# Reordering of the attention item pipeline across ScalarE, TensorE and VectorE, with a two-slot `d` buffer and new waits on the shared PSUM bank

A Trainium2 kernel in raw Bass, reviewed for correctness before it was run.

## The reference

~~~python
import numpy as np
import jax
import jax.numpy as jnp
def _softmax(x, axis=-1):
    return jax.nn.softmax(x, axis=axis)
def _gelu(x):
    return jax.nn.gelu(x, approximate=True)
def _silu(x):
    return jax.nn.silu(x)
def _sigmoid(x):
    return jax.nn.sigmoid(x)
def _layernorm(x, axis=-1, eps=1e-05):
    m = jnp.mean(x, axis=axis, keepdims=True)
    v = jnp.var(x, axis=axis, keepdims=True)
    return (x - m) / jnp.sqrt(v + eps)
def _scatter_add(tgt, idx, src, axis=0):
    return tgt.at[idx].add(src)
def _segment_sum(src, seg, n):
    return jax.ops.segment_sum(src, seg, n)
kernel_name = 'mk_seq_postln_d1_jaxref_r8_d09523'
def setup_inputs(seed: int=0):
    np.random.seed(seed)
    _w = jnp.asarray
    def _L0_attn_setup():
        import jax, jax.numpy as jnp
        import numpy as np
        DEPTH, DIM, DFF, VOCAB = (4, 64, 256, 512)
        EPS = 1e-05
        def layernorm(x, w, b):
            mu = jnp.mean(x, axis=-1, keepdims=True)
            var = jnp.mean((x - mu) ** 2, axis=-1, keepdims=True)
            return (x - mu) * jax.lax.rsqrt(var + EPS) * w + b
        def sconv(x, phazor_c, last_conv_c):
            B, L, D = x.shape
            r = jnp.abs(phazor_c)
            p = jnp.tanh(r) * jnp.exp(1j * jnp.angle(phazor_c))
            prog = p[None, :] ** jnp.arange(L, dtype=jnp.float32)[:, None]
            filt_fft = jnp.fft.fft(prog, n=2 * L, axis=0)
            x_fft = jnp.fft.fft(x.astype(jnp.complex64), n=2 * L, axis=1)
            conv = jnp.fft.ifft(filt_fft[None] * x_fft, axis=1)[:, :L]
            conv = conv + last_conv_c[None, None, :] * prog[None] * p[None, None, :]
            return conv.real.astype(x.dtype)
        def _forward(x, Win, bin, ln1_w, ln1_b, phz_re, phz_im, lc_re, lc_im, sc_lin, ln2_w, ln2_b, W1, b1, W2, b2, lnl_w, lnl_b, Wout, bout):
            h = jnp.einsum('blv,dv->bld', x, Win) + bin
            def body(h, p):
                l1w, l1b, pr, pi, lr, li, scl, l2w, l2b, w1, b1_, w2, b2_ = p
                y = jax.nn.silu(layernorm(h, l1w, l1b))
                y = sconv(y, pr + 1j * pi, lr + 1j * li)
                h = h + y * scl
                y = layernorm(h, l2w, l2b)
                y = jax.nn.silu(jnp.einsum('bld,fd->blf', y, w1) + b1_)
                y = jnp.einsum('blf,df->bld', y, w2) + b2_
                return (h + y, None)
            xs = (ln1_w, ln1_b, phz_re, phz_im, lc_re, lc_im, sc_lin, ln2_w, ln2_b, W1, b1, W2, b2)
            h, _ = jax.lax.scan(body, h, xs)
            h = layernorm(h, lnl_w, lnl_b)
            return jnp.einsum('bld,vd->blv', h, Wout) + bout
        key = jax.random.key(seed)
        ks = jax.random.split(key, 20)
        f32 = jnp.float32
        inp = {}
        inp['x'] = jax.random.normal(ks[0], (2, 512, VOCAB), dtype=f32)
        inp['Win'] = jax.random.normal(ks[1], (DIM, VOCAB), dtype=f32) * VOCAB ** (-0.5)
        inp['bin'] = jnp.zeros((DIM,), f32)
        inp['ln1_w'] = jnp.ones((DEPTH, DIM), f32)
        inp['ln1_b'] = jnp.zeros((DEPTH, DIM), f32)
        ang = 2 * np.pi * jnp.arange(DIM, dtype=f32) / DIM
        mag = jnp.abs(jax.random.normal(ks[2], (DEPTH, DIM), dtype=f32))
        inp['phz_re'] = mag * jnp.cos(ang)[None]
        inp['phz_im'] = mag * jnp.sin(ang)[None]
        inp['lc_re'] = jax.random.normal(ks[3], (DEPTH, DIM), dtype=f32)
        inp['lc_im'] = jax.random.normal(ks[4], (DEPTH, DIM), dtype=f32)
        inp['sc_lin'] = jnp.ones((DEPTH, DIM), f32)
        inp['ln2_w'] = jnp.ones((DEPTH, DIM), f32)
        inp['ln2_b'] = jnp.zeros((DEPTH, DIM), f32)
        inp['W1'] = jax.random.normal(ks[5], (DEPTH, DFF, DIM), dtype=f32) * DIM ** (-0.5)
        inp['b1'] = jnp.zeros((DEPTH, DFF), f32)
        inp['W2'] = jax.random.normal(ks[6], (DEPTH, DIM, DFF), dtype=f32) * DFF ** (-0.5)
        inp['b2'] = jnp.zeros((DEPTH, DIM), f32)
        inp['lnl_w'] = jnp.ones((DIM,), f32)
        inp['lnl_b'] = jnp.zeros((DIM,), f32)
        inp['Wout'] = jax.random.normal(ks[7], (VOCAB, DIM), dtype=f32) * DIM ** (-0.5)
        inp['bout'] = jnp.zeros((VOCAB,), f32)
        return inp
    _L0_attn_in = _L0_attn_setup()
    def _L0_ffn_setup():
        import jax, jax.numpy as jnp
        import numpy as np
        H = 512
        I = 1376
        CS = 8
        CB = 8192
        def _dequant(codebook, idx):
            return codebook[idx].reshape(idx.shape[0], -1)
        key = jax.random.key(seed)
        k0, k1, k2, k3, k4 = jax.random.split(key, 5)
        x = jax.random.normal(k0, (4, 256, H), dtype=jnp.float32)
        codebook = jax.random.normal(k1, (CB, CS), dtype=jnp.float32)
        idx_gate = jax.random.randint(k2, (I, H // CS), 0, CB, dtype=jnp.int32)
        idx_up = jax.random.randint(k3, (I, H // CS), 0, CB, dtype=jnp.int32)
        idx_down = jax.random.randint(k4, (H, I // CS), 0, CB, dtype=jnp.int32)
        return {'x': x, 'codebook': codebook, 'idx_gate': idx_gate, 'idx_up': idx_up, 'idx_down': idx_down}
    _L0_ffn_in = _L0_ffn_setup()
    _d = {'L0_attn_x': _L0_attn_in['x'], 'L0_attn_Win': _L0_attn_in['Win'], 'L0_attn_bin': _L0_attn_in['bin'], 'L0_attn_ln1_w': _L0_attn_in['ln1_w'], 'L0_attn_ln1_b': _L0_attn_in['ln1_b'], 'L0_attn_phz_re': _L0_attn_in['phz_re'], 'L0_attn_phz_im': _L0_attn_in['phz_im'], 'L0_attn_lc_re': _L0_attn_in['lc_re'], 'L0_attn_lc_im': _L0_attn_in['lc_im'], 'L0_attn_sc_lin': _L0_attn_in['sc_lin'], 'L0_attn_ln2_w': _L0_attn_in['ln2_w'], 'L0_attn_ln2_b': _L0_attn_in['ln2_b'], 'L0_attn_W1': _L0_attn_in['W1'], 'L0_attn_b1': _L0_attn_in['b1'], 'L0_attn_W2': _L0_attn_in['W2'], 'L0_attn_b2': _L0_attn_in['b2'], 'L0_attn_lnl_w': _L0_attn_in['lnl_w'], 'L0_attn_lnl_b': _L0_attn_in['lnl_b'], 'L0_attn_Wout': _L0_attn_in['Wout'], 'L0_attn_bout': _L0_attn_in['bout'], 'L0_ffn_codebook': _L0_ffn_in['codebook'], 'L0_ffn_idx_gate': _L0_ffn_in['idx_gate'], 'L0_ffn_idx_up': _L0_ffn_in['idx_up'], 'L0_ffn_idx_down': _L0_ffn_in['idx_down']}
    _x0 = _d['L0_attn_x']
    _d['L0_attn_x'] = jax.random.normal(jax.random.fold_in(jax.random.key(seed), 1), (1, 2048, 512), dtype=_x0.dtype)
    del _x0
    return _d
def reference(L0_attn_x, L0_attn_Win, L0_attn_bin, L0_attn_ln1_w, L0_attn_ln1_b, L0_attn_phz_re, L0_attn_phz_im, L0_attn_lc_re, L0_attn_lc_im, L0_attn_sc_lin, L0_attn_ln2_w, L0_attn_ln2_b, L0_attn_W1, L0_attn_b1, L0_attn_W2, L0_attn_b2, L0_attn_lnl_w, L0_attn_lnl_b, L0_attn_Wout, L0_attn_bout, L0_ffn_codebook, L0_ffn_idx_gate, L0_ffn_idx_up, L0_ffn_idx_down):
    def _L0_attn_ref(x, Win, bin, ln1_w, ln1_b, phz_re, phz_im, lc_re, lc_im, sc_lin, ln2_w, ln2_b, W1, b1, W2, b2, lnl_w, lnl_b, Wout, bout):
        import jax, jax.numpy as jnp
        import numpy as np
        DEPTH, DIM, DFF, VOCAB = (4, 64, 256, 512)
        EPS = 1e-05
        def layernorm(x, w, b):
            mu = jnp.mean(x, axis=-1, keepdims=True)
            var = jnp.mean((x - mu) ** 2, axis=-1, keepdims=True)
            return (x - mu) * jax.lax.rsqrt(var + EPS) * w + b
        def sconv(x, phazor_c, last_conv_c):
            B, L, D = x.shape
            r = jnp.abs(phazor_c)
            p = jnp.tanh(r) * jnp.exp(1j * jnp.angle(phazor_c))
            prog = p[None, :] ** jnp.arange(L, dtype=jnp.float32)[:, None]
            filt_fft = jnp.fft.fft(prog, n=2 * L, axis=0)
            x_fft = jnp.fft.fft(x.astype(jnp.complex64), n=2 * L, axis=1)
            conv = jnp.fft.ifft(filt_fft[None] * x_fft, axis=1)[:, :L]
            conv = conv + last_conv_c[None, None, :] * prog[None] * p[None, None, :]
            return conv.real.astype(x.dtype)
        def _forward(x, Win, bin, ln1_w, ln1_b, phz_re, phz_im, lc_re, lc_im, sc_lin, ln2_w, ln2_b, W1, b1, W2, b2, lnl_w, lnl_b, Wout, bout):
            h = jnp.einsum('blv,dv->bld', x, Win) + bin
            def body(h, p):
                l1w, l1b, pr, pi, lr, li, scl, l2w, l2b, w1, b1_, w2, b2_ = p
                y = jax.nn.silu(layernorm(h, l1w, l1b))
                y = sconv(y, pr + 1j * pi, lr + 1j * li)
                h = h + y * scl
                y = layernorm(h, l2w, l2b)
                y = jax.nn.silu(jnp.einsum('bld,fd->blf', y, w1) + b1_)
                y = jnp.einsum('blf,df->bld', y, w2) + b2_
                return (h + y, None)
            xs = (ln1_w, ln1_b, phz_re, phz_im, lc_re, lc_im, sc_lin, ln2_w, ln2_b, W1, b1, W2, b2)
            h, _ = jax.lax.scan(body, h, xs)
            h = layernorm(h, lnl_w, lnl_b)
            return jnp.einsum('bld,vd->blv', h, Wout) + bout
        return _forward(x, Win, bin, ln1_w, ln1_b, phz_re, phz_im, lc_re, lc_im, sc_lin, ln2_w, ln2_b, W1, b1, W2, b2, lnl_w, lnl_b, Wout, bout)
    def _L0_ffn_ref(x, codebook, idx_gate, idx_up, idx_down):
        import jax, jax.numpy as jnp
        import numpy as np
        H = 512
        I = 1376
        CS = 8
        CB = 8192
        def _dequant(codebook, idx):
            return codebook[idx].reshape(idx.shape[0], -1)
        Wg = _dequant(codebook, idx_gate)
        Wu = _dequant(codebook, idx_up)
        Wd = _dequant(codebook, idx_down)
        g = jnp.einsum('bsh,ih->bsi', x, Wg)
        u = jnp.einsum('bsh,ih->bsi', x, Wu)
        h = jax.nn.silu(g) * u
        return jnp.einsum('bsi,hi->bsh', h, Wd)
    x = L0_attn_x
    x = _layernorm(x + _L0_attn_ref(x, L0_attn_Win, L0_attn_bin, L0_attn_ln1_w, L0_attn_ln1_b, L0_attn_phz_re, L0_attn_phz_im, L0_attn_lc_re, L0_attn_lc_im, L0_attn_sc_lin, L0_attn_ln2_w, L0_attn_ln2_b, L0_attn_W1, L0_attn_b1, L0_attn_W2, L0_attn_b2, L0_attn_lnl_w, L0_attn_lnl_b, L0_attn_Wout, L0_attn_bout), axis=-1)
    x = _layernorm(x + _L0_ffn_ref(x, L0_ffn_codebook, L0_ffn_idx_gate, L0_ffn_idx_up, L0_ffn_idx_down), axis=-1)
    return x
_drawn_inputs = setup_inputs
def setup_inputs(seed=0):
    import zlib
    import numpy as np
    out = dict(_drawn_inputs(seed))
    spreads = {'L0_attn_bin': (0.0, 0.1),
     'L0_attn_ln1_w': (1.0, 0.2),
     'L0_attn_ln1_b': (0.0, 0.1),
     'L0_attn_sc_lin': (1.0, 0.2),
     'L0_attn_ln2_w': (1.0, 0.2),
     'L0_attn_ln2_b': (0.0, 0.1),
     'L0_attn_b1': (0.0, 0.1),
     'L0_attn_b2': (0.0, 0.1),
     'L0_attn_lnl_w': (1.0, 0.2),
     'L0_attn_lnl_b': (0.0, 0.1),
     'L0_attn_bout': (0.0, 0.1)}
    factors = {'L0_attn_lc_re': 6.355, 'L0_attn_lc_im': 4.905}
    for name, (base, spread) in spreads.items():
        noise = np.random.default_rng([zlib.crc32(name.encode()), seed]).standard_normal(out[name].shape)
        drawn = base * np.exp(spread * noise) if base else spread * noise
        out[name] = jnp.asarray(drawn.astype(out[name].dtype))
    for name, factor in factors.items():
        out[name] = (out[name] * factor).astype(out[name].dtype)
    return out
~~~

## The kernel before

This version passed the check below.

Parts that the change does not touch are left out, as marked.

~~~python
from contextlib import ExitStack
import numpy as np
import concourse.bass as bass
from concourse import mybir
F32 = mybir.dt.float32
F32R = mybir.dt.float32r
I32 = mybir.dt.int32
U16 = mybir.dt.uint16
ALU = mybir.AluOpType
ACT = mybir.ActivationFunctionType
P = 128
EPS = 1e-5
TINY = 1e-30
LN1_W, LN1_B, SC_LIN, LN2_W, LN2_B, B2, PHZ_RE, PHZ_IM, LC_RE, LC_IM, B1 = range(11)
PER_LAYER = 12
COS_C, SIN_C, DECAY, STATE0, B1P, B2C = 12, 13, 14, 15, 16, 18
LAYER_COLS = 19
def build(nc, a, out):
    L, D = a["L0_attn_ln1_w"].shape
    T, V = a["L0_attn_x"].shape[1:]
    FF = a["L0_attn_W1"].shape[1]
    CB, CS = a["L0_ffn_codebook"].shape
    INNER = a["L0_ffn_idx_gate"].shape[0]
    C = 512
    NC = T // C
    NT = T // P
    TPC = C // P
    KT = V // P
    FK = FF // P
    FULL = INNER // P
    REST = INNER - FULL * P
    TILES = FULL + 1
    JG = V // CS
    JD = P // CS
    JP = 2 * JG
    QUADS = JP // 4
    UNIT = QUADS // 2
    TURNS, PARTS = 4, 4
    BOTH = (0, 5)
    POOLED = sorted([2 * k + 1 for k in range(FULL)] + [2 * k for k in BOTH])
    UP_AFTER = (0, 0, 4, 7, 13, 17, 20, 24, 25, 26, 30, 33)
# ... lines 42 to 45 left out
    ORDER = [(unit, turn, part) for unit in range(2 * TILES) for turn in turns_of(unit) for part in range(PARTS)]
    ALL_QUADS = len(ORDER)
    LOW = 512
    LT = LOW // P
    HIGH = CB // LOW
    NL = L * PER_LAYER
    LNL_W, LNL_B, BIN, ROWS = NL, NL + 1, NL + 2, NL + 3
    ITEMS = L * NC
    WRING = 4
    BCS = 5
    RING = 3
    UPS = 2
    LEAD = 4
    IRING = RING + 1
    SUB = 32
    CHOSEN = 5
    EARLY = 8
    AHEAD_QUADS = sum(unit < 2 for unit, _, _ in ORDER) + LEAD
    ODD_SHARES = 5
    FIRST_SHARES = 9
    AHEAD_STEPS = range(9, 17)
    TURN_DOWN = (4, 3)
    TURN_LAST = 20
    REFILL = 12
    FIRST_DOWN = 13
    def shares_of(k):
        return FIRST_SHARES if k == 0 else ODD_SHARES if k % 2 and k < FULL - 1 else len(quads_of(k)) // NC
    def chunk_at(k, slot):
        c, share = divmod(slot, shares_of(k))
        return c + (1 if k == 0 else 0), share
    def last_of(k):
        return NC + 1 if k % 2 and k < FULL - 1 else NC
    def turn_slot(k):
        return TURN_LAST if k == FULL - 1 else TURN_DOWN[k % 2]
    def quads_in(t):
        slots = AHEAD_QUADS - EARLY
        return range(EARLY + -(-t * slots // ITEMS), EARLY + -(-(t + 1) * slots // ITEMS))
    def cand_of(quad):
        return quad % 3 if quad < AHEAD_QUADS else (quad - AHEAD_QUADS) % 3
    def cand_freed_by(quad):
        return max((q for q in range(quad) if cand_of(q) == cand_of(quad)), default=-1)
    def quads_of(k):
        first, last = (min(ALL_QUADS, sum(unit < 2 * n + 2 for unit, _, _ in ORDER) + LEAD) for n in (k, k + 1))
        return range(first, last)
    def unit_of(quad):
# ... lines 91 to 99 left out
    def rows_in(unit):
        return P if unit // 2 < FULL else REST
    def width(quad):
        return rows_in(unit_of(quad))
# ... lines 104 to 108 left out
    parts = nc.dram_tensor("index_parts", (FULL, QUADS, 2, 4, P), U16).ap()
    parts_rest = nc.dram_tensor("index_parts_rest", (QUADS, 2, 4, REST), U16).ap()
    with ctx:
        def sb(name, shape, dt=F32, where=ctx):
            return where.enter_context(nc.sbuf_tensor(name, shape, dt))
        def sem(name):
            return ctx.enter_context(nc.semaphore(name))
        bank = [ctx.enter_context(nc.psum_tensor(f"bank{i}", [P, 512], F32)) for i in range(5)]
        cand = [ctx.enter_context(nc.psum_tensor(f"cand{i}", [P, 512], F32)) for i in range(3)]
# ... lines 118 to 137 left out
        with setup_ctx, attn_ctx:
            def st(name, shape, dt=F32):
                return sb(name, shape, dt, setup_ctx)
            def at(name, shape, dt=F32):
                return sb(name, shape, dt, attn_ctx)
            xt = [st(f"xt{b}", [P, KT, C]) for b in range(2)]
            idx_high = st("idx_high", [P, TILES, JP])
            idx_low = st("idx_low", [P, TILES, JP])
            book_in = st("book_in", [P, HIGH, LT, CS])
            iota_low = st("iota_low", [P, LT], I32)
            iota_m = st("iota_m", [P, 1], I32)
            parts_t = [st(f"parts_t{b}", [JP, 2, P], U16) for b in range(3)]
            rows = st("rows", [ROWS, P])
            cosp = st("cosp", [P, L, 10])
            sinp = st("sinp", [P, L, 10])
            small = st("small", [P, 12, L])
            sgn = st("sgn", [P, 1])
            perm = st("perm", [P, P])
            turn_a = st("turn_a", [P, L, P])
            w1_in = st("w1_in", [P, L * FK, D])
            w2_in = st("w2_in", [D, L, FF])
            win_in = st("win_in", [D, V])
            wout_in = st("wout_in", [P, KT, D])
            wint = st("wint", [P, KT, P])
            bout_row = st("bout_row", [1, V])
            w1t = at("w1t", [P, L, P])
            w2t = at("w2t", [P, L, FK, P])
            turn = at("turn", [P, L, P])
            mix = at("mix", [P, L, P])
            tab = at("tab", [P, L, C])
            work = at("work", [P, 13, C])
            h = at("h", [P, T])
            state = at("state", [P, 1])
            woutt = at("woutt", [D + 1, V])
            cols = at("cols", [P, L, LAYER_COLS])
            stats_in = at("stats_in", [P, NT, 6])
            last_cols = at("last_cols", [P, 4])
            mean_p = at("mean_p", [P, P])
            centre = at("centre", [P, P])
        sq1, rs1, xn, y, u, g, d = (work[:, n, :] for n in range(7))
        sq2 = [work[:, 7 + b, :] for b in range(2)]
        rs2, g2 = work[:, 9, :], work[:, 10, :]
        ff = work[:, 11:13, :]
        hn = [work[0:D + 1, 3 + b, :] for b in range(2)]
        tmp, tabq = work[:, 5:9, :], work[:, 9:13, :]
        stats_out = chosen[0][:, 0:6 * NT].rearrange("p (t s) -> p t s", s=6)
        high_i, low_i = (b[:, :, :].bitcast(I32) for b in (idx_high, idx_low))
        raw = work[:, 1:4, :].rearrange("p n c -> p (n c)")[:, 0:TILES * JP].rearrange("p (k j) -> p k j", k=TILES).bitcast(I32)
        x1t_hi, x1t_lo = [], []
        for c in range(NC):
            x1t_hi.append(sb(f"x1t_hi{c}", [P, KT, C], F32R))
            x1t_lo.append(sb(f"x1t_lo{c}", [P, KT, C], F32R))
        act_hi = sb("act_hi", [P, 2, T], F32R)
        act_lo = sb("act_lo", [P, 2, T], F32R)
        wd = [sb(f"wd{b}", [P, 2, V], F32R) for b in range(2)]
        prod = sb("prod", [P, 2, C])
        act_rest = [b[:, :, :].rearrange("p q n -> p (q n)") for b in one_hot]
        wd_rest = x1t_hi[0][:, 0:2, :]
        def act_of(k):
            return (act_hi[:, k % 2, :], act_lo[:, k % 2, :]) if k < FULL else act_rest
        def wd_of(k):
            return wd[k % 2] if k < FULL else wd_rest
        sem_names = """consts_made masks_made iotas_made eps_made means_made centre_made
            first_index_in index_in index_down_in index_up_kept idx_cleared first_split idx_split rows_in x_in0 x_in1 x_in2 x_in3 w_in bout_in book_in
            parts_turned parts_kept parts_out0 parts_out1 parts_out2 turned_x x_kept turned_w w_kept rows_turned cols_made sums_made b1_made bout_sum bout_made
            h_sum h_begun phase_sqrt phase_tanh q_made mag_made link layer_made book_made
            sq1_made var1 rs1_made normed1 silu_made turned_back scanned damped rotated state_kept mixed h_mid
            sq2_made var2 rs2_made normed2 spread ff_made ff_back h_made hn_made
            attn_out x_added stats_made aggregated rstd_made shift_made x1_made x1_turned x1_hi x1_lo
            bc_in0 bc_in1 bc_in2 bc_in3 bc_in4 one_hot_made candidates chosen_made summed picked_hi picked_lo
# ... lines 208 to 210 left out
        ROW_DMAS = 10 + FK + 3
        block = ctx.enter_context(nc.Block())
        @block.sync
        def _(sp):
# ... lines 215 to 217 left out
            def spread_parts(quad):
# ... lines 219 to 222 left out
                if quad >= BCS:
                    sp.wait_ge(s["chosen_made"], quad - BCS + 1)
                whole = parts[n] if n < FULL else parts_rest
                src = whole[slot:slot + 1].rearrange("o m j p -> o (m j p)").to_broadcast([P, 8 * nw])
                sp.dma_start(bc[quad % BCS][:, 0:8 * nw], src).then_inc(s[f"bc_in{quad % BCS}"], 16)
            def parts_out(k):
                sp.wait_ge(s["parts_kept"], k + 1)
                whole, nw = (parts[k], P) if k < FULL else (parts_rest, REST)
                for m in range(2):
                    sp.dma_start(whole[:, m, :, :], parts_t[k % 3][:, m, 0:nw]).then_inc(s[f"parts_out{k % 3}"], 16)
            def refill(k):
                columns = JD if k < FULL else REST // CS
                done = k - IRING
                sp.wait_ge(s[f"down_in{done % RING}"], 16 * KT * JD * (done // RING + 1))
# ... lines 237 to 281 left out
        def _(pool):
# ... lines 283 to 304 left out
            def gather_up(n):
                pool.wait_ge(s["index_up_kept"], 2 if POOLED[n] >= 2 else 1)
                if n >= UPS:
                    pool.wait_ge(s["summed"], rounds_through(POOLED[n - UPS]))
# ... lines 309 to 330 left out
        def _(act):
# ... lines 332 to 369 left out
            def square1(i):
                if i < NC:
                    act.wait_ge(s["h_begun"], i + 1)
                else:
                    act.wait_ge(s["h_made"], i - NC + 1)
                if i:
                    act.wait_ge(s["var1"], i)
                c = i % NC
                act.activation(sq1, h[:, c * C:(c + 1) * C], ACT.Square).then_inc(s["sq1_made"], 1)
            keep_parts(0, bank[0])
            keep_x(0, bank[1])
# ... lines 381 to 415 left out
            def square2(i):
                c = i % NC
                act.wait_ge(s["h_mid"], i + 1)
                if i >= 2:
                    act.wait_ge(s["var2"], i - 1)
                act.activation(sq2[i % 2], h[:, c * C:(c + 1) * C], ACT.Square).then_inc(s["sq2_made"], 1)
            def root1(i):
                act.wait_ge(s["var1"], i + 1)
                if i:
                    act.wait_ge(s["normed1"], min(i, ITEMS))
                if i > ITEMS:
                    act.wait_ge(s["hn_made"], i - ITEMS)
                root(rs1, bank[1][:, :]).then_inc(s["rs1_made"], 1)
            def root2(i):
                act.wait_ge(s["var2"], i + 1)
                if i:
                    act.wait_ge(s["normed2"], i)
                root(rs2, bank[2][:, :]).then_inc(s["rs2_made"], 1)
            def silus(i):
                lay = cols[:, i // NC, :]
                act.wait_ge(s["spread"], i + 1)
                if i:
                    act.wait_ge(s["ff_back"], i)
                for k in range(FK):
                    done = act.activation(ff[:, k, :], bank[1 + k][:, :], ACT.Silu, bias=lay[:, B1P + k:B1P + k + 1])
                done.then_inc(s["ff_made"], 1)
            kept = 0
            for t in range(ITEMS):
                root1(t)
                if t >= 2:
                    root2(t - 2)
                lay = cols[:, t // NC, :]
                act.wait_ge(s["normed1"], t + 1)
                if t:
                    act.wait_ge(s["scanned"], t)
                act.activation(y, xn, ACT.Silu, bias=lay[:, LN1_B:LN1_B + 1], scale=lay[:, LN1_W:LN1_W + 1]).then_inc(s["silu_made"], 1)
                if t:
                    square2(t - 1)
                if t >= 2:
                    silus(t - 2)
                square1(t + 1)
                act.preload_act_table(ACT.Abs_reciprocal_sqrt)
                while kept < unit_of(quads_in(t)[0]):
                    keep_picked(kept)
                    kept += 1
            root1(ITEMS)
            root2(ITEMS - 2)
            square2(ITEMS - 1)
            silus(ITEMS - 2)
            square1(ITEMS + 1)
            root1(ITEMS + 1)
            root2(ITEMS - 1)
            for n in range(NT + 2):
                if n == 2:
                    silus(ITEMS - 1)
                    square1(ITEMS + 2)
                if n == 4:
                    root1(ITEMS + 2)
                if n == 5:
                    square1(ITEMS + 3)
                if n == 7:
                    root1(ITEMS + 3)
                if n >= 2:
                    keep_x1(n - 2)
# ... lines 480 to 497 left out
            for k in range(FULL):
                shares = shares_of(k)
                quads = quads_of(k)
                for slot, quad in enumerate(quads):
                    c, share = chunk_at(k, slot)
                    if c < NC and share == shares // 2:
# ... lines 504 to 535 left out
        def _(pe):
            def mm(dst, lhs, rhs, start=True, stop=True):
                return pe.matmul(dst, lhs, rhs, start=start, stop=stop)
            def exact3(dst, wt, v, start, stop):
                mm(dst, wt[0], v[0], start, False)
                mm(dst, wt[0], v[1], False, False)
                return mm(dst, wt[1], v[0], False, stop)
            def turn_parts(k, dst):
                for m, part in enumerate((idx_low, idx_high)):
# ... lines 545 to 552 left out
            def h_in(c, dst):
                pe.wait_ge(s["x_kept"], (c + 1) * TPC)
                for k in range(KT):
                    done = mm(dst[:, :], wint[:, k, :], xt[c % 2][:, k, :], k == 0, k == KT - 1)
                done.then_inc(s["h_sum"], 1)
            def candidates(quad):
# ... lines 559 to 568 left out
                for m in range(2):
                    for q in range(LT):
                        done = mm(cand[cand_of(quad)][:, 0:nw], book[m][:, q, :], one_hot[quad % 2][:, q, 0:nw],
                                  m == 0 and q == 0, m == 1 and q == LT - 1)
                done.then_inc(s["candidates"], 1)
# ... lines 574 to 588 left out
            def turn_up(unit):
                n = POOLED.index(unit)
                pe.wait_ge(s[f"up_in{n % UPS}"], 16 * JD * (n // UPS + 1))
                for q in range(KT):
                    for part in range(PARTS):
                        column = (PARTS * q + part) * CS
                        mm(bank[3 + unit % 2][part * SUB:part * SUB + CS, q * P:(q + 1) * P], stage_up[n % UPS][:, column:column + CS], ident[:, :],
                           False, False)
            pe.wait_ge(s["masks_made"], 1)
# ... lines 598 to 606 left out
            for half, (dst, free) in enumerate(((bank[2], 2), (bank[0], 3))):
                pe.wait_ge(s["x_kept"], free)
                for n in range(4):
                    done = mm(dst[n % FK * D:(n % FK + 1) * D, n // FK * P:(n // FK + 1) * P], w1_in[:, half * 4 + n, :], ident[:, :])
                done.then_inc(s["turned_w"], 1)
            pe.wait_ge(s["centre_made"], 1)
            pe.wait_ge(s["x_kept"], 4)
            for n in range(4):
                done = mm(bank[1][:, n * P:(n + 1) * P], w2_in[:, n // FK, (n % FK) * P:(n % FK + 1) * P], centre[0:D, :])
            done.then_inc(s["turned_w"], 1)
            pe.wait_ge(s["w_kept"], 1)
            for n in range(4, 8):
                done = mm(bank[2][:, (n - 4) * P:(n - 3) * P], w2_in[:, n // FK, (n % FK) * P:(n % FK + 1) * P], centre[0:D, :])
            done.then_inc(s["turned_w"], 1)
            pe.wait_ge(s["w_kept"], 2)
            for k in range(KT):
                done = mm(bank[0][:, k * P:(k + 1) * P], win_in[:, k * P:(k + 1) * P], centre[0:D, :])
            done.then_inc(s["turned_w"], 1)
            pe.wait_ge(s["w_kept"], 3)
# ... lines 626 to 633 left out
            for m in range(L * FK):
                half = slice(m % FK * D, (m % FK + 1) * D)
                mm(bank[m % FK * 2][:, m // FK:m // FK + 1], w1t[half, m // FK, :], cols[half, m // FK, LN2_B:LN2_B + 1])
            for l in range(L):
                mm(bank[0][:, 8 + l:9 + l], centre[0:D, :], cols[0:D, l, B2:B2 + 1])
            mm(bank[0][:, 12:13], centre[0:D, :], last_cols[0:D, 2:3]).then_inc(s["sums_made"], 1)
            pe.wait_ge(s["w_kept"], 6)
            mm(bank[1][0:1, :], last_cols[0:D, 1:2], woutt[0:D, :]).then_inc(s["bout_sum"], 1)
            pe.wait_ge(s["b1_made"], 1)
            h_in(0, bank[2])
# ... lines 644 to 692 left out
            pe.wait_ge(s["layer_made"], 1)
            pe.wait_ge(s["means_made"], 1)
            def turn_x1(tile):
                pe.wait_ge(s["x1_made"], tile + 1)
                if tile >= 2:
                    pe.wait_ge(s["x1_lo"], tile - 1)
                else:
                    pe.wait_ge(s["chosen_made"], AHEAD_QUADS)
                for k in range(KT):
                    done = pe.transpose(turned_x1[tile % 2][:, k * P:(k + 1) * P], x[:, tile, k * P:(k + 1) * P], ident[:, :])
                done.then_inc(s["x1_turned"], 1)
            def project(tile):
                c = tile // TPC
                pe.wait_ge(s["hn_made"], c + 1)
                if tile >= 2:
                    pe.wait_ge(s["x_added"], tile - 1)
                elif tile:
                    pe.wait_ge(s["picked_lo"], 2)
                else:
                    pe.wait_ge(s["chosen_made"], AHEAD_QUADS)
                mm(projected[tile % 2][:, :], hn[c % 2][:, (tile % TPC) * P:(tile % TPC + 1) * P], woutt[:, :]
                   ).then_inc(s["attn_out"], 1)
            def mixed(i):
                pe.wait_ge(s["damped"], i + 1)
                if i >= 3:
                    pe.wait_ge(s["h_made"], i - 2)
                mm(bank[0][:, :], mix[:, i // NC, :], d).then_inc(s["mixed"], 1)
            def variance1(i):
                pe.wait_ge(s["sq1_made"], i + 1)
                if i >= 3:
                    pe.wait_ge(s["ff_made"], min(ITEMS, i - 2))
                if i > ITEMS:
                    pe.wait_ge(s["rs1_made"], i)
                mm(bank[1][:, :], mean_p[0:D, :], sq1[0:D, :]).then_inc(s["var1"], 1)
            def variance2(i):
                t = i + 2
                pe.wait_ge(s["sq2_made"], i + 1)
                if t < ITEMS and t % NC:
                    pe.wait_ge(s["state_kept"], t // NC * (NC - 1) + t % NC)
                if i:
                    pe.wait_ge(s["ff_made"], i)
                mm(bank[2][:, :], mean_p[D:P, :], sq2[i % 2][D:P, :]).then_inc(s["var2"], 1)
            def back(i):
                pe.wait_ge(s["ff_made"], i + 1)
                pe.wait_ge(s["h_mid"], min(ITEMS, i + 3))
                if i:
                    pe.wait_ge(s["h_made"], i)
                for k in range(FK):
                    done = mm(bank[0][:, :], w2t[:, i // NC, k, :], ff[:, k, :], k == 0, k == FK - 1)
                done.then_inc(s["ff_back"], 1)
            def spread(i):
                pe.wait_ge(s["normed2"], i + 1)
                pe.wait_ge(s["rs1_made"], min(ITEMS + 2, i + 3))
                pe.wait_ge(s["rs2_made"], i + 1)
                for k in range(FK):
                    half = slice(k * D, (k + 1) * D)
                    done = mm(bank[1 + k][:, :], w1t[half, i // NC, :], g2[half, :])
                done.then_inc(s["spread"], 1)
            for t in range(ITEMS):
                quads = quads_in(t)
                if t % NC:
                    pe.wait_ge(s["scanned"], t)
                    if t >= 3:
                        pe.wait_ge(s["ff_made"], t - 2)
                    mm(bank[2][:, 0:1], turn[:, t // NC, :], g[:, C - 1:C]).then_inc(s["rotated"], 1)
                if t:
                    mixed(t - 1)
                variance1(t)
                if t >= 2:
                    variance2(t - 2)
                if t >= 3:
                    back(t - 3)
                candidates(quads[0])
                if t >= 2:
                    spread(t - 2)
                for quad in quads[1:]:
                    candidates(quad)
                for quad in quads:
                    add_up(quad - 1)
            def turn_down(k, n):
                if k % 2 or k == FULL:
                    pe.wait_ge(s["w_lo"], k)
                elif k:
                    pe.wait_ge(s["down_added"], NT * (k // 2))
                else:
                    pe.wait_ge(s["ff_made"], ITEMS)
                pe.wait_ge(s[f"down_in{k % RING}"], 16 * KT * (k // RING * JD + n // CS))
                for q in range(KT):
                    done = pe.transpose(bank[2][0:n, q * P:(q + 1) * P], stage_down[k % RING][:, q, 0:n], ident[:, :])
                done.then_inc(s["turned_down"], 1)
            def hidden(k, n, c, share, shares):
                done = NC * k + c
                count = 2 * KT * 3
                for m in range(share * count // shares, (share + 1) * count // shares):
                    is_up, (q, part) = m // (KT * 3), divmod(m % (KT * 3), 3)
                    first, last = m % (KT * 3) == 0, m % (KT * 3) == KT * 3 - 1
                    wt = w[(2 * k + is_up) % WRING]
                    dst, made, seen = (1, "up_made", "product") if is_up else (0, "gate_made", "gate_silu")
                    if c == 0 and first:
                        pe.wait_ge(s["picked_lo"], 2 * k + is_up + 1)
# ... lines 793 to 796 left out
                    if first and not done:
                        pe.wait_ge(s["h_made"], ITEMS)
                        pe.wait_ge(s["rs1_made"], ITEMS + NC)
                    now = mm(bank[dst][0:n, :], wt[:, part // 2, q, 0:n], (x1t_hi, x1t_lo, x1t_hi)[part][c][:, q, :], first, last)
                    if last:
                        now.then_inc(s[made], 1)
            mixed(ITEMS - 1)
            variance1(ITEMS)
            variance2(ITEMS - 2)
# ... lines 806 to 825 left out
            def down(k, tiles, t, banks):
# ... lines 827 to 835 left out
                for m, tile in enumerate(tiles):
                    n = P if tile < FULL else REST
                    hi, lo = act_of(tile)
                    done = exact3(banks[t % len(banks)], (hi[0:n, tok], lo[0:n, tok]),
                                  (wd_of(tile)[0:n, 0, :], wd_of(tile)[0:n, 1, :]), m == 0, m == len(tiles) - 1)
                done.then_inc(s["down_made"], 1)
            for k in range(FULL):
                shares = shares_of(k)
                quads = quads_of(k)
                for slot in range(len(quads) + 1):
                    if slot < len(quads):
                        candidates(quads[slot])
                    if slot:
                        c, share = chunk_at(k, slot - 1)
# ... lines 850 to 853 left out
                    if k % 2 and k < FULL - 1 and 0 <= slot - FIRST_DOWN < NT:
                        down(k, (k - 1, k), slot - FIRST_DOWN, (bank[2][:, :],))
                    if slot < len(quads):
                        if quads[slot] > AHEAD_QUADS:
                            add_up(quads[slot] - 2)
            add_up(ALL_QUADS - 1)
            for c in range(NC + 1):
                if c < NC:
                    hidden(FULL, REST, c, 0, 1)
                if c == 0:
                    turn_down(FULL, REST)
                else:
                    for t in range((c - 1) * TPC, c * TPC):
                        down(FULL, (FULL - 2, FULL - 1, FULL), t, (bank[2][:, :], cand[0][:, :], cand[1][:, :], cand[2][:, :]))
        @block.vector
        def _(v):
# ... lines 870 to 895 left out
            def keep_rest(unit):
# ... lines 897 to 899 left out
                tt(place[:, 1, :, 0:nw], bank[3 + unit % 2][:, 0:KT * nw].rearrange("p (q n) -> p q n", q=KT),
                   place[:, 0, :, 0:nw].bitcast(F32), ALU.subtract).then_inc(s["picked_lo"], 1)
            def choose(quad):
                nw = 4 * width(quad)
                v.wait_ge(s["candidates"], quad + 1)
# ... lines 905 to 936 left out
            S = [small[:, n, :] for n in range(12)]
# ... lines 938 to 980 left out
            one_hots(1)
            choose(0)
            def double(k):
                width_k = 1 << k
# ... lines 985 to 987 left out
                ta, tb = tmp[:, :, 0:width_k], tmp[:, :, C // 2:C // 2 + width_k]
                tt(ta, tab[:, :, old], cw, ALU.mult)
                link(tt(tb, tabq[:, :, old], sw, ALU.mult))
                link(tt(tab[:, :, new], ta, tb, ALU.subtract))
                if k < 8:
                    tt(ta, tab[:, :, old], sw, ALU.mult)
                    link(tt(tb, tabq[:, :, old], cw, ALU.mult))
                    tt(tabq[:, :, new], ta, tb, ALU.add)
# ... lines 996 to 1002 left out
            one_hots(2)
            choose(1)
            v.wait_ge(s["index_in"], 64)
            link(v.tensor_scalar(by_quad(low_i, 1, TILES), strided(raw, 1, TILES), LOW - 1, None, ALU.bitwise_and))
# ... lines 1007 to 1011 left out
            one_hots(3)
            choose(2)
            double(3)
            double(4)
            one_hots(4)
            choose(3)
            double(5)
            one_hots(5)
            choose(4)
            double(6)
            one_hots(6)
            choose(5)
            double(7)
            one_hots(7)
            choose(6)
            double(8)
            sg = sgn[:, 0:1].to_broadcast([P, L])
            v.tensor_copy(cols[:, :, COS_C], cosp[:, :, 9])
            link(tt(cols[:, :, SIN_C], sinp[:, :, 9], sg, ALU.mult))
            tt(S[0], cols[:, :, LC_RE], tab[:, :, 1], ALU.mult)
            link(tt(S[1], cols[:, :, LC_IM], tabq[:, :, 1], ALU.mult))
            link(tt(S[4], S[0], S[1], ALU.subtract))
            link(tt(cols[:, :, STATE0], S[4], sg, ALU.mult))
            for l in range(L):
                v.tensor_scalar(mix[:, l, :], centre[:, :], cols[:, l, SC_LIN:SC_LIN + 1], None, ALU.mult)
                link(v.tensor_scalar(turn_a[:, l, :], perm[:, :], cols[:, l, SIN_C:SIN_C + 1], None, ALU.mult))
                done = v.scalar_tensor_tensor(turn[:, l, :], ident[:, :], cols[:, l, COS_C:COS_C + 1], turn_a[:, l, :], ALU.mult, ALU.add)
            done.then_inc(s["layer_made"], 1)
            one_hots(8)
            choose(7)
            v.wait_ge(s["layer_made"], 1)
            v.wait_ge(s["b1_made"], 1)
            v.wait_ge(s["phase_tanh"], 1)
            def measure(t, n):
                stats = (stats_in if n < NT else stats_out)[:, t, :]
                v.bn_stats(stats, x[:, t, :]).then_inc(s["stats_made"], 1)
            def aggregate(t, n):
                v.wait_ge(s["stats_made"], n + 1)
                v.bn_aggr(mv[:, t, :], (stats_in if n < NT else stats_out)[:, t, :]).then_inc(s["aggregated"], 1)
            def make_shift(first, n, roots):
                v.wait_ge(s["rstd_made"], roots)
# ... lines 1053 to 1055 left out
            def keep_lo(t):
                v.wait_ge(s["x1_hi"], t + 1)
                tok = slice((t % TPC) * P, (t % TPC + 1) * P)
                tt(x1t_lo[t // TPC][:, :, tok], turned_x1[t % 2][:, :].rearrange("p (k n) -> p k n", k=KT),
                   x1t_hi[t // TPC][:, :, tok].bitcast(F32), ALU.subtract).then_inc(s["x1_lo"], 1)
            def add_mixed(i):
                c = i % NC
                hc = h[:, c * C:(c + 1) * C]
                v.wait_ge(s["mixed"], i + 1)
                tt(hc, hc, bank[0][:, :], ALU.add).then_inc(s["h_mid"], 1)
            def norm2(i):
                lay = cols[:, i // NC, :]
                v.wait_ge(s["rs2_made"], i + 1)
                v.wait_ge(s["h_mid"], i + 1)
                if i:
                    v.wait_ge(s["spread"], i)
                v.scalar_tensor_tensor(g2, h[:, i % NC * C:(i % NC + 1) * C], lay[:, LN2_W:LN2_W + 1], rs2,
                                       ALU.mult, ALU.mult).then_inc(s["normed2"], 1)
            def add_back(i):
                hc = h[:, i % NC * C:(i % NC + 1) * C]
                v.wait_ge(s["ff_back"], i + 1)
                v.wait_ge(s["h_mid"], i + 1)
                v.scalar_tensor_tensor(hc, bank[0][:, :], cols[:, i // NC, B2C:B2C + 1], hc, ALU.add, ALU.add).then_inc(s["h_made"], 1)
            def norm_last(c):
                v.wait_ge(s["rs1_made"], ITEMS + c + 1)
                v.wait_ge(s["h_made"], ITEMS - NC + c + 1)
                if c >= 2:
                    v.wait_ge(s["attn_out"], (c - 1) * TPC)
                v.scalar_tensor_tensor(hn[c % 2][0:D, :], h[0:D, c * C:(c + 1) * C], last_cols[0:D, 0:1], rs1[0:D, :], ALU.mult, ALU.mult
                                       ).then_inc(s["hn_made"], 1)
            for t in range(ITEMS):
                l, c = divmod(t, NC)
                quads = quads_in(t)
                if c:
                    v.wait_ge(s["rotated"], l * (NC - 1) + c)
                    v.tensor_copy(state[:, :], bank[2][:, 0:1]).then_inc(s["state_kept"], 1)
                if t:
                    add_mixed(t - 1)
                one_hots(quads[0] + 1)
                v.wait_ge(s["rs1_made"], t + 1)
                if t < NC:
                    v.wait_ge(s["h_begun"], t + 1)
                else:
                    v.wait_ge(s["h_made"], t - NC + 1)
                if t:
                    v.wait_ge(s["silu_made"], t)
                tt(xn, h[:, c * C:(c + 1) * C], rs1, ALU.mult).then_inc(s["normed1"], 1)
                if t >= 2:
                    norm2(t - 2)
                if t >= 3:
                    add_back(t - 3)
                v.wait_ge(s["silu_made"], t + 1)
                tt(u, y, tab[:, l, :], ALU.mult).then_inc(s["turned_back"], 1)
                v.wait_ge(s["turned_back"], t + 1)
                if c:
                    v.wait_ge(s["state_kept"], l * (NC - 1) + c)
                begin = state[:, :] if c else cols[:, l, STATE0:STATE0 + 1]
                v.tensor_tensor_scan(g, cols[:, l, DECAY:DECAY + 1].to_broadcast([P, C]), u, begin, ALU.mult, ALU.add
                                     ).then_inc(s["scanned"], 1)
                v.wait_ge(s["scanned"], t + 1)
                if t:
                    v.wait_ge(s["mixed"], t)
                tt(d, g, tab[:, l, :], ALU.mult).then_inc(s["damped"], 1)
                choose(quads[0])
                for quad in quads[1:]:
                    one_hots(quad + 1)
                    choose(quad)
            for b in range(2):
                v.memset(hn[b][D:D + 1, :], 1.0)
            add_mixed(ITEMS - 1)
            norm_last(0)
            norm2(ITEMS - 2)
            add_back(ITEMS - 3)
            for n in range(NT + 2):
                if n == 1:
                    norm2(ITEMS - 1)
                    add_back(ITEMS - 2)
                if n == 2:
                    norm_last(1)
                if n == 4:
                    add_back(ITEMS - 1)
                if n == 5:
                    norm_last(2)
                if n == 8:
                    norm_last(3)
                if n < NT:
                    v.wait_ge(s["attn_out"], n + 1)
                    tt(x[:, n, :], x[:, n, :], projected[n % 2][:, :], ALU.add).then_inc(s["x_added"], 1)
# ... lines 1144 to 1168 left out
            for k in range(FULL):
                shares = shares_of(k)
                quads = quads_of(k)
                for slot, quad in enumerate(quads):
                    if slot == 0 and k % 2:
                        product(k - 1, P, NC - 1)
# ... lines 1175 to 1182 left out
                    if quad > AHEAD_QUADS:
                        choose(quad - 1)
                    c, share = chunk_at(k, slot)
                    if 1 <= c < last_of(k) and share == 1:
# ... lines 1187 to 1189 left out
                if k % 2 and k < FULL - 1:
                    for t in range(len(quads) - 1 - FIRST_DOWN, NT):
                        add_down(k // 2, t, (bank[2][:, :],))
            choose(ALL_QUADS - 1)
            product(FULL - 1, P, NC - 1)
            keep_rest(2 * TILES - 1)
# ... lines 1196 to 1214 left out
_INS = ["L0_attn_x", "L0_attn_Win", "L0_attn_bin", "L0_attn_ln1_w", "L0_attn_ln1_b", "L0_attn_phz_re", "L0_attn_phz_im",
# ... lines 1216 to 1218 left out
def kernel(**inputs):
# ... lines 1220 to 1223 left out
    for name in _INS:
        array = np.ascontiguousarray(inputs[name])
        arrays[f"in_{name}"] = array
        args[name] = nc.dram_tensor(f"in_{name}", array.shape, mybir.dt.from_np(array.dtype), kind="ExternalInput").ap()
    shape = inputs["L0_attn_x"].shape
    out = nc.dram_tensor("out_x", shape, F32, kind="ExternalOutput").ap()
# ... lines 1230 to 1233 left out
~~~

## The change

The change shortens the critical path of the 16-item attention pipeline. The mixing matmul and its addition into `h` move later in each trip, behind the feed-forward work of older items, and `silus` runs ahead of `square2`. `d` gets a second slot so that damping item t need not wait for the mixing matmul of item t-1. The waits on `h_made` and `h_mid` in `mixed` and `back` are rewritten for the new order in which the two share `bank[0]`.

~~~diff
--- before.py
+++ after.py
@@ -164,18 +164,19 @@
             w2t = at("w2t", [P, L, FK, P])
             turn = at("turn", [P, L, P])
             mix = at("mix", [P, L, P])
             tab = at("tab", [P, L, C])
-            work = at("work", [P, 13, C])
+            work = at("work", [P, 14, C])
             h = at("h", [P, T])
             state = at("state", [P, 1])
             woutt = at("woutt", [D + 1, V])
             cols = at("cols", [P, L, LAYER_COLS])
             stats_in = at("stats_in", [P, NT, 6])
             last_cols = at("last_cols", [P, 4])
             mean_p = at("mean_p", [P, P])
             centre = at("centre", [P, P])
-        sq1, rs1, xn, y, u, g, d = (work[:, n, :] for n in range(7))
+        sq1, rs1, xn, y, u, g = (work[:, n, :] for n in range(6))
+        d = [work[:, n, :] for n in (6, 13)]
         sq2 = [work[:, 7 + b, :] for b in range(2)]
         rs2, g2 = work[:, 9, :], work[:, 10, :]
         ff = work[:, 11:13, :]
         hn = [work[0:D + 1, 3 + b, :] for b in range(2)]
@@ -448,12 +449,12 @@
                 act.wait_ge(s["normed1"], t + 1)
                 if t:
                     act.wait_ge(s["scanned"], t)
                 act.activation(y, xn, ACT.Silu, bias=lay[:, LN1_B:LN1_B + 1], scale=lay[:, LN1_W:LN1_W + 1]).then_inc(s["silu_made"], 1)
+                if t >= 2:
+                    silus(t - 2)
                 if t:
                     square2(t - 1)
-                if t >= 2:
-                    silus(t - 2)
                 square1(t + 1)
                 act.preload_act_table(ACT.Abs_reciprocal_sqrt)
                 while kept < unit_of(quads_in(t)[0]):
                     keep_picked(kept)
@@ -713,11 +714,11 @@
                 mm(projected[tile % 2][:, :], hn[c % 2][:, (tile % TPC) * P:(tile % TPC + 1) * P], woutt[:, :]
                    ).then_inc(s["attn_out"], 1)
             def mixed(i):
                 pe.wait_ge(s["damped"], i + 1)
-                if i >= 3:
-                    pe.wait_ge(s["h_made"], i - 2)
-                mm(bank[0][:, :], mix[:, i // NC, :], d).then_inc(s["mixed"], 1)
+                if i >= 2:
+                    pe.wait_ge(s["h_made"], min(ITEMS - NC + 1, i - 1))
+                mm(bank[0][:, :], mix[:, i // NC, :], d[i % 2]).then_inc(s["mixed"], 1)
             def variance1(i):
                 pe.wait_ge(s["sq1_made"], i + 1)
                 if i >= 3:
                     pe.wait_ge(s["ff_made"], min(ITEMS, i - 2))
@@ -733,9 +734,9 @@
                     pe.wait_ge(s["ff_made"], i)
                 mm(bank[2][:, :], mean_p[D:P, :], sq2[i % 2][D:P, :]).then_inc(s["var2"], 1)
             def back(i):
                 pe.wait_ge(s["ff_made"], i + 1)
-                pe.wait_ge(s["h_mid"], min(ITEMS, i + 3))
+                pe.wait_ge(s["h_mid"], i + 2 if i < ITEMS - 3 else ITEMS)
                 if i:
                     pe.wait_ge(s["h_made"], i)
                 for k in range(FK):
                     done = mm(bank[0][:, :], w2t[:, i // NC, k, :], ff[:, k, :], k == 0, k == FK - 1)
@@ -754,18 +755,18 @@
                     pe.wait_ge(s["scanned"], t)
                     if t >= 3:
                         pe.wait_ge(s["ff_made"], t - 2)
                     mm(bank[2][:, 0:1], turn[:, t // NC, :], g[:, C - 1:C]).then_inc(s["rotated"], 1)
-                if t:
-                    mixed(t - 1)
                 variance1(t)
                 if t >= 2:
                     variance2(t - 2)
                 if t >= 3:
                     back(t - 3)
                 candidates(quads[0])
                 if t >= 2:
                     spread(t - 2)
+                if t:
+                    mixed(t - 1)
                 for quad in quads[1:]:
                     candidates(quad)
                 for quad in quads:
                     add_up(quad - 1)
@@ -1088,10 +1089,8 @@
                 quads = quads_in(t)
                 if c:
                     v.wait_ge(s["rotated"], l * (NC - 1) + c)
                     v.tensor_copy(state[:, :], bank[2][:, 0:1]).then_inc(s["state_kept"], 1)
-                if t:
-                    add_mixed(t - 1)
                 one_hots(quads[0] + 1)
                 v.wait_ge(s["rs1_made"], t + 1)
                 if t < NC:
                     v.wait_ge(s["h_begun"], t + 1)
@@ -1099,12 +1098,12 @@
                     v.wait_ge(s["h_made"], t - NC + 1)
                 if t:
                     v.wait_ge(s["silu_made"], t)
                 tt(xn, h[:, c * C:(c + 1) * C], rs1, ALU.mult).then_inc(s["normed1"], 1)
+                if t >= 3:
+                    add_back(t - 3)
                 if t >= 2:
                     norm2(t - 2)
-                if t >= 3:
-                    add_back(t - 3)
                 v.wait_ge(s["silu_made"], t + 1)
                 tt(u, y, tab[:, l, :], ALU.mult).then_inc(s["turned_back"], 1)
                 v.wait_ge(s["turned_back"], t + 1)
                 if c:
@@ -1112,12 +1111,14 @@
                 begin = state[:, :] if c else cols[:, l, STATE0:STATE0 + 1]
                 v.tensor_tensor_scan(g, cols[:, l, DECAY:DECAY + 1].to_broadcast([P, C]), u, begin, ALU.mult, ALU.add
                                      ).then_inc(s["scanned"], 1)
                 v.wait_ge(s["scanned"], t + 1)
+                if t >= 2:
+                    v.wait_ge(s["mixed"], t - 1)
+                tt(d[t % 2], g, tab[:, l, :], ALU.mult).then_inc(s["damped"], 1)
+                choose(quads[0])
                 if t:
-                    v.wait_ge(s["mixed"], t)
-                tt(d, g, tab[:, l, :], ALU.mult).then_inc(s["damped"], 1)
-                choose(quads[0])
+                    add_mixed(t - 1)
                 for quad in quads[1:]:
                     one_hots(quad + 1)
                     choose(quad)
             for b in range(2):
~~~

## The check

The check is the build for the chip, then a run in the instruction-level simulator with its race detector on. The run must end, and the outputs must be finite and agree with the reference within bounds. The ways it can end:

A. it passes
B. a data race: two accesses to the same memory (SBUF, PSUM or DRAM) that nothing orders, a PSUM bank conflict among them
C. a semaphore race: a wait that different increments can meet, or an increment or clear that is not ordered with a wait and can change what the wait sees
D. deadlock or hang: instructions wait on each other for ever, whether the build finds the cycle, the simulator stops, or the run times out
E. NaN or inf turns up in an output or on the way
F. wrong values: finite, but they differ from the reference by more than the check allows
G. a read of memory that was never written or still holds another tile's data, or an access out of bounds
H. the build refuses the kernel: no space, an operand or instruction that the hardware rules do not allow, or a check of the builder such as low-precision accumulation
I. the chip stops the program with an error

## The review, before the run

Sizes: T=2048 and C=512 give NC=4, ITEMS=16, NT=16.

**New order, trip t**
- PE: `rotated`, `variance1(t)`, `variance2(t-2)`, `back(t-3)`, `candidates(quads[0])`, `spread(t-2)`, `mixed(t-1)`.
- VectorE: `xn`, `add_back(t-3)`, `norm2(t-2)`, scan, `d`, `choose(quads[0])`, `add_mixed(t-1)`.

**Deadlock.** No cycle appears.
- `square2(t-1)` needs `h_mid` t, from `add_mixed(t-1)`. That needs `mixed(t-1)`, which needs `damped` t from the previous trip and `h_made` t-2 from `add_back(t-3)` in this trip.
- `silus(t-2)` needs `spread(t-2)`, whose `normed2` comes earlier in VectorE's trip.
- `choose(quads[0])` needs `candidates(quads[0])`, which PE issues before `spread`.

**`d`.** `d[t % 2]` was last read by `mixed(t-2)`, and `v.wait_ge(s["mixed"], t - 1)` covers that. Safe.

**`work[:, 13]`.** It lies outside `tmp`, `tabq` and `raw`, and is written at t=1 before `mixed(1)` reads it. The extra 2 KiB per partition should fit, because the later tiles reuse this region and set a similar peak.

**`sq2`, `ff`, `g2`, `rs2`, banks 1 and 2.** Their waits (among them `var2`, `ff_back`, `spread`, `normed2`, `ff_made`, `state_kept`) still cover each reuse in the new order.

**`h`.** `square1(t+1)` waits for `h_made` t-2, which is `add_back(t-3)` on the same chunk. `add_back(i)` waits for `h_mid` i+1. Safe.

**`bank[0]` inside the loop.** `mixed` and `back` write it; `add_mixed` and `add_back` read it.
- `back(t-3)` follows `mixed(t-2)` and waits for `h_mid` i+2 = t-1, so `add_mixed(t-2)` has read.
- `mixed(t-1)` follows `back(t-3)` and waits for `h_made` t-2, so `add_back(t-3)` has read.
- At t=2 there is no `back` between `mixed(0)` and `mixed(1)`. `spread(0)` comes first and needs `normed2` 1, and `norm2(0)` waits for `h_mid` 1. Ordered.

**`bank[0]` leaving the loop: least trust.** Trip 15 ends with `mixed(14)`. The epilogue begins at once with `mixed(ITEMS - 1)`, so two `mixed` writes stand together with no `back` or `spread` between them. Before the overwrite, `add_mixed(14)` must have read the bank, which is `h_mid` >= 15.

`mixed(15)` waits only for `damped` >= 16 and `h_made` >= min(13, 14) = 13.
- `damped` 16 is raised in VectorE's trip 15 before `choose(quads[0])` and `add_mixed(14)`.
- `h_made` 13 is `add_back(12)`, earlier still in that trip.

Neither wait implies the read. In the old order `add_mixed(14)` came near the start of trip 15, and `back(12)`, with its own `h_mid` wait, lay between the two `mixed` writes.

The candidate work could order it by accident only if trip 15 held several quads. With s = `AHEAD_QUADS - EARLY`, the last trip gets s - ceil(15s/16) = floor(s/16) quads. Units 0 and 1 have at most 32 quads together, so s <= 28 and the last trip has one quad. The `quads[1:]` loops are empty. The remaining `add_up(quad - 1)` concerns the previous quad, chosen in trip 14.

So when `damped` 16 arrives, PE may start `mixed(15)` while VectorE is still in `choose`. `add_mixed(14)` then reads `bank[0]` during or after the overwrite. PE's write and VectorE's read of the same PSUM bytes are unordered. The PSUM page of the Trainium skill says hardware does not arbitrate such an overlap, and that the accesses must be semaphore-guarded by bank and quadrant.

`back(13)` does wait for `h_mid` 16, but it comes after the damage.

**Semaphores.** Each touched semaphore is raised by one engine in order, with unchanged counts.

**Numerics.** The arithmetic is unchanged. If the race ran undetected, item 14 would receive item 15's mix, but the detector should report first.

Chances: A 6%, B 86%, C 1%, D 2%, E 0.5%, F 3%, G 0.5%, H 0.5%, I 0.5%.
Forecast: B

## The result

The version failed with a data race.

~~~text
PsumBankConflict: PSUM bank conflict (core 0): PE WRITE(bank0) and the earlier DVE READ(bank0) both use PSUM bank 0, partitions 0-31, and nothing orders them: the earlier instruction is DVE instruction #488 and engine PE is only synchronized with DVE instructions through #486. Two engines may not access one 2048-byte PSUM bank within the same 32-partition quadrant at the same time, reads included and whether or not their bytes overlap (here partitions 0-127 on DVE and 0-127 on PE): the bank is one single-ported RAM per partition and the hardware does not arbitrate. On trn2 the NEFF runs to completion and NRT reports TRAINIUM_NC_ERROR_TYPE_PSUM_COLLISION (NRT_EXEC_COMPLETED_WITH_ERR, code 1004), a colliding read can return corrupted data and a colliding Activation or DVE write is mostly dropped; measured for every pairing of a PE write, an Activation read or write and a DVE read or write in one block, clean across quadrants and across banks. Order the two with a semaphore wait, or put them on different banks. (neuron-cc's scheduler fences such pairs, in a pass concourse does not run; Tile serializes the accesses to each PSUM bank.)
Prior Instruction I-11828 : DVE TensorTensor wait:S[mixed]>=15 out=[dt.float32@h_set+1024:[[2048, 128], [1, 512]]] in=[dt.float32@h_set+1024:[[2048, 128], [1, 512]], dt.float32@bank0_set:[[512, 128], [1, 512]]] op=AluOpType.add  update:S[h_mid]++1
Current Instruction I-5512 :  PE Matmult wait:S[h_made]>=13 out=[dt.float32@bank0_set:[[512, 128], [1, 512]]] in=[dt.float32@work_set+6656:[[7168, 128], [1, 512]], dt.float32@mix_set+384:[[512, 128], [1, 128]]] start_tensor_calc=True stop_tensor_calc=True tile_size=(128, 128) tile_position=(0, 0)  update:S[mixed]++1
~~~

## The repair

A later version passed the same check. Against the failing version:

~~~diff
--- before.py
+++ after.py
@@ -709,18 +709,20 @@
                     pe.wait_ge(s["x_added"], tile - 1)
                 elif tile:
                     pe.wait_ge(s["picked_lo"], 2)
                 else:
                     pe.wait_ge(s["chosen_made"], AHEAD_QUADS)
                 mm(projected[tile % 2][:, :], hn[c % 2][:, (tile % TPC) * P:(tile % TPC + 1) * P], woutt[:, :]
                    ).then_inc(s["attn_out"], 1)
             def mixed(i):
                 pe.wait_ge(s["damped"], i + 1)
+                if i:
+                    pe.wait_ge(s["h_mid"], i)
                 if i >= 2:
                     pe.wait_ge(s["h_made"], min(ITEMS - NC + 1, i - 1))
                 mm(bank[0][:, :], mix[:, i // NC, :], d[i % 2]).then_inc(s["mixed"], 1)
             def variance1(i):
                 pe.wait_ge(s["sq1_made"], i + 1)
                 if i >= 3:
                     pe.wait_ge(s["ff_made"], min(ITEMS, i - 2))
                 if i > ITEMS:
                     pe.wait_ge(s["rs1_made"], i)
~~~

## Why

The fault lies in the new order of work at the end of the item loop, together with the waits of `mixed`:

`pe.wait_ge(s["damped"], i + 1)`
`pe.wait_ge(s["h_made"], min(ITEMS - NC + 1, i - 1))`

`mixed(i)` overwrites `bank[0]`. The previous `mixed(i - 1)` left its result there, and `add_mixed(i - 1)` must read it first; that read raises `h_mid` to i. Neither wait in `mixed` names `h_mid`.

Inside the loop another instruction supplies the order. In trip t, `back(t-3)` comes before `mixed(t-1)`. With i = t-1 it waits for `h_mid` >= (i-2)+2 = i, which is exactly the read of `mixed(i - 1)`. For i = 1 there is no `back`. There, `spread(0)` waits for `normed2` 1, and `norm2(0)` waits for `h_mid` 1.

The chain breaks after the loop. With ITEMS = 16, PE's trip 15 runs `back(12)`, which waits for `h_mid` 14, and ends with `mixed(14)` plus candidate work. The next PE write of `bank[0]` is `mixed(ITEMS - 1)`, that is `mixed(15)`, and no `back` stands between.

Its waits are `damped` >= 16 and `h_made` >= min(13, 14) = 13. In VectorE's trip 15, `add_back(12)` raises `h_made` to 13. Then the write of `d[t % 2]` raises `damped` to 16, then comes `choose(quads[0])`, and only then `add_mixed(14)`. Both waits are met by instructions before the read.

The message fits number for number:
- The DVE read waits for `mixed>=15` and writes `h` at offset 1024 = 2 * 512, chunk 2, so i = 14.
- The PE write waits for `h_made>=13`, takes `work` at 6656 = 13 * 512, the odd slot of `d`, and `mix` at 384 = 3 * 128, layer 3, so i = 15.
- PE is synchronised with DVE through #486 while the read is #488. This agrees with the `damped` producer lying just before `choose` and `add_mixed(14)`, though the body of `choose` is left out.

In the old order `mixed(14)` stood early in trip 15. `back(12)` followed and waited for `h_mid` 15, so the read of `mixed(14)` came before it, and `mixed(15)` came after it on PE. The change moved `mixed` behind `back` and lowered the wait of `back` to i + 2. That fits the loop but leaves the hand-over to the epilogue uncovered.

The repair adds to `mixed`:

`if i: pe.wait_ge(s["h_mid"], i)`

For i = 15 it waits for `h_mid` 15, which `add_mixed(14)` raises when its read completes. This orders the two accesses, so it is a cure and does not merely silence the checker. It adds no cycle: `add_mixed(14)` ends VectorE's trip 15 and does not depend on `mixed(15)`. For i = 1 to 14 it restates an order already present. The repair has no other lines.

The cap of 13 on `h_made` was not the error. `h_made` 14 comes from `add_back(13)`, which VectorE's epilogue places after `add_mixed(15)`. That instruction needs `mixed(15)`, so waiting for 14 there would close a cycle (not run).

The message lists the DVE read as the earlier instruction, so in this run it came first and the value was not yet lost. The evidence does not show whether the failing version would also have given wrong output.

## On a chip

Yes, it can do harm: the PSUM page of the Trainium skill says the hardware does not arbitrate a TensorE write against a VectorE access of one bank and quadrant, that the run completes with status 1004, and that colliding reads mostly return wrong data. By the code, if the write instead finished before the read began, `add_mixed(14)` would add item 15's mix into item 14's chunk of `h`. Whether the two meet depends on timing, and no chip run is shown.

## The review in hindsight

The review named the exact pair, `mixed(15)` over `add_mixed(14)` on `bank[0]`, and the right letter. The deciding step was not to stop at the steady state but to follow the hand-over: "Trip 15 ends with `mixed(14)`. The epilogue begins at once with `mixed(ITEMS - 1)`". It then placed `damped` 16 and `h_made` 13 before the read in VectorE's order. It also counted the quads of the last trip, which excluded an accidental order through the candidate work.

The sentence "`add_mixed(14)` then reads `bank[0]` during or after the overwrite." describes the possible case opened by the "may" in the sentence before it. The tool lists the read as the earlier instruction, so in this run that case did not occur; what was missing was the order. The place given to `back(13)` is right although its call is left out: it waits for `h_mid` 16, which `add_mixed(15)` raises, and that waits for `mixed(15)`.

## What to carry to other kernels

When instructions that share a PSUM bank are reordered inside a pipelined loop, write out the bank's writers and readers in order for the first trips, a steady trip, and the passage from the last trip into the epilogue. A wait carried by a neighbouring instruction of the writing engine protects the bank only where that neighbour still stands between the two writes. Before each overwrite, check that a wait, directly or through other engines' waits, leads back to the completion of the last reader; a producer semaphore raised earlier on the reader's engine does not cover it.
